# A change to a kernel

A Trainium2 kernel in raw Bass for eight cores. Each change is traced through the code before it is run; then its result is given, and at the end why.

## The inputs

From the reference program:

~~~python
kernel_name = 'mk_decoder_postln_d2_seqx_r4_b2f7f0'
~~~

The reference program's inputs, by name, type and shape, before any split over the cores:

~~~text
x: float32 [2, 1024, 256]
ctx_1024: float32 [2, 77, 256]
fside_1x16xSxS2_0: float32 [1, 16, 1024, 77]
mask_Bx1xSxS2_ik1: int32 [2, 1, 1024, 77]
L0_attn_gamma_h: float32 [256]
L0_attn_wq_h: float32 [256, 512]
L0_attn_wkv_h: float32 [256, 1024]
L0_attn_wo_h: float32 [512, 256]
L0_attn_ln_g: float32 [256]
L0_attn_ln_b: float32 [256]
L0_attn_wqkv_l: float32 [256, 1536]
L0_attn_wo_l: float32 [512, 256]
L0_attn_rt_q: float32 [256]
L0_attn_rt_kv: float32 [256]
L0_xattn_Wq: float32 [256, 256]
L0_xattn_bq: float32 [256]
L0_xattn_Wk: float32 [256, 256]
L0_xattn_bk: float32 [256]
L0_xattn_Wv: float32 [256, 256]
L0_xattn_bv: float32 [256]
L0_xattn_Wo: float32 [256, 256]
L0_ffn_fast_b: float32 [16, 16]
L0_ffn_w_fc: float32 [1024, 256]
L0_ffn_w_proj: float32 [256, 1024]
L0_ffn_u: float32 [1024, 16]
L0_ffn_v: float32 [16, 256]
L0_ffn_gate: float32 []
L1_attn_qkv_w: float32 [768, 256]
L1_attn_temperature: float32 [16, 1, 1]
L1_attn_proj_w: float32 [256, 256]
L1_attn_proj_b: float32 [256]
L1_xattn_w_out: float32 [256, 256]
L1_ffn_v_first: float32 [4, 512, 256]
L1_ffn_capital_shares: float32 [3]
L1_ffn_ln1_w: float32 [256]
L1_ffn_ln1_b: float32 [256]
L1_ffn_ln2_w: float32 [256]
L1_ffn_ln2_b: float32 [256]
L1_ffn_Wr: float32 [256, 256]
L1_ffn_Wv: float32 [256, 256]
L1_ffn_Wo: float32 [256, 256]
L1_ffn_Ws: float32 [256, 256]
L1_ffn_K_rwkv: float32 [2, 256, 1024]
L1_ffn_V_rwkv: float32 [2, 1024, 256]
L1_ffn_conf_rwkv: float32 [2, 256]
L1_ffn_W1: float32 [256, 256]
L1_ffn_W2: float32 [256, 256]
L1_ffn_W3: float32 [256, 256]
L1_ffn_conf_trans: float32 [256]
L1_ffn_w_diff: float32 [256]
L1_ffn_W_aff: float32 [256, 3]
L1_ffn_W_bridge: float32 [256, 256]
~~~

## The kernel

This version passes the check below. Parts that the changes do not touch are left out, as marked.

~~~python
from contextlib import ExitStack
import concourse.bass as bass
from concourse import mybir
F32 = mybir.dt.float32
FR = mybir.dt.float32r
BF16 = mybir.dt.bfloat16
I32 = mybir.dt.int32
ALU = mybir.AluOpType
ACT = mybir.ActivationFunctionType
AXX = mybir.AxisListType.X
P = 128
B, N, D = 2, 1024, 256
T = N // P
U = T // 2
DC = D // P
NC = 512
NH = N // NC
CORES = 8
CPB = CORES // B
NO = N // CPB
TO = NO // P
PAD = 64
NP = N + 2 * PAD
H0, DH = 8, 64
PAIRS = H0 * DH // P
NSEL = 256
KEYS = 256
H, DK = 16, 16
WIN = 64
S2 = 77
HG = 4
HID = 1024
HT = HID // P
RANK = 16
COMB = 6
ROWS = COMB * DK + 1
WP = PAIRS * (T + 2)
LEAD = 6
COMPARE_AFTER = (6, 10)
HIGH_AFTER = 26
EXPERT = ("Wr", "Wv", "Wo", "Ws", "W1", "W2", "W3")
NEG = -1.0e30
EPS = 1.0e-5
FIRST_CONSTS = 4
MASK_CONSTS = 10
CONSTS = 22
ONCE = 10
class Ring:
    def __init__(self, name, banks, full, free):
        self.name, self.banks, self.full, self.free = name, banks, full, free
    def bank(self, k):
        return self.banks[k % len(self.banks)]
def decoder(nc, a, out):
    ctx = ExitStack()
    with ctx:
        def sb(name, cols, dt=F32, parts=P):
            return ctx.enter_context(nc.sbuf_tensor(name, [parts] + list(cols), dt))
        def sem(name):
            return ctx.enter_context(nc.semaphore(name))
        X = sb("X", [T, D])
        with ExitStack() as space:
            OHT = space.enter_context(nc.sbuf_tensor("OHT", [P, NSEL // P, N], FR))
        XN = sb("XN", [T, D])
        XT = sb("XT", [2, DC, NP], FR)
        XO = sb("XO", [TO, D])
        XOT = sb("XOT", [DC, NO])
# ... lines 67 to 72 left out
        ctxT = sb("ctxT", [DC, S2])
        ctxV = sb("ctxV", [D], parts=S2)
# ... lines 75 to 81 left out
        headm = sb("headm", [8])
# ... lines 83 to 88 left out
        gatew = sb("gatew", [DC, 8])
        bvb = sb("bvb", [D], parts=S2)
        nhalf = sb("nhalf", [32])
        st = sb("st", [T, 6])
# ... lines 93 to 111 left out
        def overlay(name, off, cols):
            with ExitStack() as space:
                if off:
                    space.enter_context(nc.sbuf_tensor(f"before_{name}", [P, off], F32))
                return space.enter_context(nc.sbuf_tensor(name, [P] + list(cols), FR))
        XS = overlay("XS", 0, [2, T, D])
        OH = overlay("OH", 4096, [4, 2, NSEL])
# ... lines 119 to 128 left out
        SQ = overlay("SQ", 0, [NH, 2, HT, NC])
        wkv1P = overlay("wkv1P", 24576, [2, DC, 2 * D])
        R = sb("R", [34816])
        def r(off, *dims, parts=P):
            n = 1
            for d in dims:
                n *= d
            v = R[0:parts, off:off + n]
            if len(dims) == 2:
                return v.rearrange("p (a b) -> p a b", a=dims[0])
            if len(dims) == 3:
                return v.rearrange("p (a b c) -> p a b c", a=dims[0], b=dims[1])
            if len(dims) == 4:
                return v.rearrange("p (a b c d) -> p a b c d", a=dims[0], b=dims[1], c=dims[2])
            return v
        wqkv = r(0, DC, 3 * 512)
        E = r(0, 2, H0, KEYS)
        Srow = r(4096, 2, N)
        junk = R[:, 31232:33280].bitcast(BF16).rearrange("p (i n) -> p i n", i=4)
        PT = r(4096, 3, 4, P)
# ... lines 149 to 162 left out
        def hk(p):
            return r(12288 + 512 * p if p < 2 else 5632 + 512 * (p - 2), 2, KEYS)
# ... lines 165 to 169 left out
        sc1, hi1, lo1, hi2, lo2 = r(10240, HID), r(11264, HID), r(12288, HID), r(20736, D), r(20992, D)
        lr_v, lr_p, lr_fb, lr_u = r(26016, D, parts=RANK), r(26272, D, parts=RANK), r(26528, RANK, parts=RANK), r(26624, HID, parts=RANK)
        maskI = R[0:S2, 4096:5120].bitcast(I32)
        maskN = r(5120, N, parts=S2)
        oTx = r(15360, DC, N)
        AT = r(31744, 6, NC, parts=S2)
        hr = r(26624, 4, NC)
        sqf = r(28672, 2, NC)
        Y = r(29696, 2, D)
        KT = R[:, 0:8192].bitcast(BF16).rearrange("p (h n) -> p h n", h=H)
        QT = R[:, 8192:8192 + H * NO // 2].bitcast(BF16).rearrange("p (h n) -> p h n", h=H)
        V32 = r(16384, T, H, 32)
        Pb = r(20480, 4, 4, NO)
        QS = R[:, 20480:20480 + 776 * 4].bitcast(BF16).rearrange("p (r s h c) -> p r s h c", r=2, s=2, h=H)
        qkn = r(23584, 512)
        OTp = r(24576, 4, NO)
        OS = r(28672, NO)
        RC = r(29184, NO)
        r1 = r(29696, 512)
        qrest = r(30208, 512)
        junkf = r(30720, 2, D)
        wqkv1 = r(31232, DC, 3 * D)
        projp = r(32768, 4, D)
        kblk1 = r(0, DC, 8, S2)
        vpad1 = r(1232, H, 32, parts=S2)
        w_out = r(1744, DC, D)
        biasb = r(8192, TO, H, S2)
        SC = r(2256, TO, H, S2)
        PTx = r(11888, 2, H, P, parts=S2)
        oT1 = r(28672, DC, NO)
        XP = r(29696, TO, D)
        w7 = r(16384, 7, DC, D)
        Krw = r(20480, 2, DC, HID)
        Vrw = r(24576, 2, HT, D)
        SG = r(8192, DC, NO)
        G = r(9216, DC, NO)
        ST = r(10240, DC, NO)
        TT = r(11264, DC, NO)
        SS2 = r(12288, DC, NO)
        He = r(0, 2, HT, NO)
        PS = ctx.enter_context(nc.psum_tensor("PS", [P, 8, 512], F32))
        bk = [PS[:, i, :] for i in range(8)]
        def ring(name, banks):
            return Ring(name, banks, sem(f"{name}_full"), sem(f"{name}_free"))
        A = ring("act_bank", [bk[i] for i in (0, 1, 2, 3)])
        V = ring("dve_bank", [bk[i] for i in (4, 5, 6, 7)])
        SR = ring("score_bank", [bk[i] for i in (4, 5, 6, 7)])
        TR = ring("probT_bank", [bk[i] for i in (1, 2)])
        OR = ring("wout_bank", [bk[i] for i in (0, 3)])
        S1 = ring("self_bank", [PS[:, 2 * i:2 * i + 2, :] for i in range(3)])
        O1 = ring("sout_bank", [bk[6]])
        R1 = ring("den_bank", [bk[7]])
        ld_xT = sem("ld_xT")
        ld_wqkv = sem("ld_wqkv")
# ... lines 224 to 228 left out
        ld_wout = sem("ld_wout")
# ... lines 230 to 254 left out
        sqh_ready = sem("sqh_ready")
# ... lines 256 to 266 left out
        v_zero = sem("v_zero")
        vpad1_zero = sem("vpad1_zero")
        mask_ready = sem("mask_ready")
        masked = sem("masked")
        sq_ready = sem("sq_ready")
# ... lines 272 to 274 left out
        ot_ready = sem("ot_ready")
        kv1_ready = sem("kv1_ready")
        mx_ready = sem("mx_ready")
        sc_shift = sem("sc_shift")
# ... lines 279 to 289 left out
        marks = {}
# ... lines 291 to 301 left out
            def __init__(self, e):
                self.e, self.n, self.k = e, {}, 0
            def step(self):
                self.k += 1
                return 1
            def steps(self):
                return self.k
            def job(self, q):
                return self.n.get(q.name, 0)
            def bank(self, q):
                return q.bank(self.job(q) - 1)
            def take(self, q):
                self.n[q.name] = self.job(q) + 1
                return self.job(q)
            def claim(self, q):
                self.n[q.name] = self.job(q) + 1
                return self.job(q) > len(q.banks)
            def space(self, q):
                return self.job(q) - len(q.banks)
            def total(self, q, k=None):
                return self.job(q) if k is None else k
        def part(i, w, s, step=1, n=1):
            v = QS[:, i, w, :, 0:96].rearrange("p h (s d) -> p h s d", d=DK)
            return v[:, :, s] if n == 1 else v[:, :, s:s + step * (n - 1) + 1:step]
        def rep(v, n):
            return v.unsqueeze(2).to_broadcast([P, H, n, DK])
        def heads(buf, i):
            return buf[:, D * i:D * i + D].rearrange("p (h d) -> p h d", h=H)
        @block.tensor
        def _(pe):
# ... lines 332 to 335 left out
            def accumulate(dst, pairs, first=True, last=True):
                for i, (lhsT, rhs) in enumerate(pairs):
                    ins = mm(dst, lhsT, rhs, start=(first and i == 0), stop=(last and i == len(pairs) - 1))
                return ins
            def split3(wide, moving):
                return [(wide(0), moving(0)), (wide(0), moving(1)), (wide(1), moving(0))]
            def turn(u, src, q=V):
                xn[0] += 1
                pe.wait_ge(xn_ready, xn[0])
                if g.claim(q):
                    pe.wait_ge(q.free, g.space(q))
                s = g.bank(q)
                for c in range(DC):
                    for j in range(2):
                        ins = pe.transpose(s[:, 256 * c + P * j:256 * c + P * j + P],
                                           src[:, 2 * u + j, P * c:P * c + P], ident[:])
                ins.then_inc(q.full, 1)
                mark("turn", q)
            def await_turned():
                pe.wait_ge(V.free, g.total(V, marks["turn"][-1]))
            def turn_own(src):
                if g.claim(A):
                    pe.wait_ge(A.free, g.space(A))
                s = g.bank(A)
                for c in range(DC):
                    for j in range(TO):
                        ins = pe.transpose(s[:, NO * c + P * j:NO * c + P * j + P], src[:, j, P * c:P * c + P], ident[:])
                ins.then_inc(A.full, 1)
            def xo(c, t):
                return XOT[:, c, P * t:P * t + P]
            def xt(i, c, t):
                return XT[:, i, c, PAD + P * t:PAD + P * t + P]
            def xh(i, c, n):
                return XT[:, i, c, PAD + NC * n:PAD + NC * n + NC]
            def project(w, rhs):
                return [pair for c in range(DC) for pair in split3(lambda i: w(i, c), lambda i: rhs(i, c))]
            def mark(name, q):
                marks.setdefault(name, []).append(g.job(q))
            def routes(k):
                for n in range(NH):
                    if g.claim(A):
                        pe.wait_ge(A.free, g.space(A))
                    accumulate(g.bank(A), [(rtb[:, k, c], xT0[:, c, NC * n:NC * n + NC]) for c in range(DC)]).then_inc(A.full, 1)
                mark("srow", A)
# ... lines 380 to 473 left out
            def probs(k):
                i, p = k // PAIRS, k % PAIRS
                pe.wait_ge(e_norm, (k + 1))
                if g.claim(TR):
                    pe.wait_ge(TR.free, g.space(TR))
                s = g.bank(TR)
                for e in range(2):
                    for c in range(2):
                        ins = pe.transpose(s[:, P * (2 * e + c):P * (2 * e + c) + P],
                                           E[:, i % 2, 2 * p + e, P * c:P * c + P], ident[:])
                ins.then_inc(TR.full, 1)
# ... lines 485 to 498 left out
            def project_context():
                pe.wait_ge(SR.free, WP)
                pe.wait_ge(ld_once, 16 * ONCE)
                pe.wait_ge(ld_ctx, 32)
                if g.claim(V):
                    pe.wait_ge(V.free, g.space(V))
                s = g.bank(V)
                for m in range(DC):
                    accumulate(s[:, P * m:P * m + S2], [(xw[:, 1, c, P * m:P * m + P], ctxT[:, c]) for c in range(DC)])
                accumulate(s[0:S2, 256:512], [(ctxT[:, c], xw[:, 2, c]) for c in range(DC)]).then_inc(V.full, 1)
            wbank = [None]
            for k in range(-LEAD, WP + 1):
# ... lines 511 to 528 left out
            for u in range(U):
                if u == 2:
# ... lines 531 to 538 left out
                    mm(g.bank(V)[0:RANK, 0:D], lr_fb, lr_v, start=True, stop=True).then_inc(V.full, 1)
                    mark("lr", V)
                if u == 3:
                    pe.wait_ge(abs_sum, 2)
# ... lines 543 to 559 left out
                ins.then_inc(V.full, 1)
            mark("l0", V)
            turn(1, X)
            pe.wait_ge(V.free, g.total(V, marks["lr"][0]))
            for c in range(DC):
                for n in range(NH):
                    if g.claim(A):
                        pe.wait_ge(A.free, g.space(A))
                    mm(g.bank(A), lr_p[:, P * c:P * c + P], lr_u[:, NC * n:NC * n + NC], start=True, stop=True).then_inc(A.full, 1)
            mark("lowrank", A)
            pe.wait_ge(xw0_split, 1)
            for n in range(NH):
                await_turned()
                for m in range(DC):
# ... lines 574 to 579 left out
                    accumulate(s, project(lambda i, c: xw0[:, i, c, P * m:P * m + P], lambda i, c: xh(i, c, n))).then_inc(V.full, 1)
                    mark("q", V)
            pe.wait_ge(kb_split, 1)
            slot = [None]
            mark("silu", A)
            def silu_scores(k):
                n, h = k // H, k % H
                if g.claim(A):
                    pe.wait_ge(A.free, g.space(A))
                s = g.bank(A)
                accumulate(s[0:S2], split3(lambda i: kbP[:, i, h // 8, h % 8],
                                           lambda i: (qH, qL)[i][:, h // 8, NC * n:NC * n + NC])).then_inc(A.full, 1)
            def silu_out(k):
                h = k % H
                if k % 8 == 0:
                    if g.claim(V):
                        pe.wait_ge(V.free, g.space(V))
                    slot[0] = g.bank(V)
                pe.wait_ge(masked, (k + 1))
                j = 32 * ((h % 8) // 2)
                ins = mm(slot[0][j:j + 32, :], vpad0[:, h], AT[:, k % 6], start=(h % 2 == 0), stop=(h % 2 == 1))
                if k % 8 == 7:
                    ins.then_inc(V.full, 1)
            for k in range(NH * H + 4):
                if k < NH * H:
                    silu_scores(k)
                if k >= 4:
                    silu_out(k - 4)
            mark("xout", V)
            pe.wait_ge(V.free, g.total(V))
            for u in range(U):
# ... lines 611 to 621 left out
            for n in range(NH):
                await_turned()
                for m in range(HT):
                    if n == 0 and m == 2:
                        turn(2, X)
                        turn(3, X)
                    if g.claim(A):
                        pe.wait_ge(A.free, g.space(A))
                    s = g.bank(A)
                    accumulate(s, project(lambda i, c: W1P[:, i, c, P * m:P * m + P], lambda i, c: xh(i, c, n))).then_inc(A.full, 1)
                    mark("relu", A)
            own_turned = []
            for u in range(U):
                if u == U - 1:
                    turn(0, X)
                if g.claim(V):
                    pe.wait_ge(V.free, g.space(V))
                s = g.bank(V)
                pe.wait_ge(sq_ready, (HT * (u // 2 + 1)))
                for j in range(2):
                    q = P * (2 * (u % 2) + j)
                    ins = accumulate(s[:, D * j:D * j + D], [(SQ[:, u // 2, i, k, q:q + P], W2P[:, k]) for k in range(HT) for i in range(2)])
                ins.then_inc(V.full, 1)
            for u in range(1, U):
                turn(u, X)
            pe.wait_ge(wkv1_split, 2)
            def split_T(i):
                pe.wait_ge(qs_ready, (i + 1))
                src = QS[:, i % 2, 1] if i < T else QS[:, i - T, 0]
                for hh in range(2):
                    if g.claim(A):
                        pe.wait_ge(A.free, g.space(A))
                    s = g.bank(A).bitcast(BF16)
                    for h in range(8):
                        ins = pe.transpose(s[0:ROWS, P * h:P * h + P], src[:, 8 * hh + h], identb[:])
                    ins.then_inc(A.full, 1)
                mark("split", A)
            def project_kv(t):
                pe.wait_ge(V.free, g.total(V, marks["turn"][t // 2 - U]))
                if g.claim(V):
                    pe.wait_ge(V.free, g.space(V))
                accumulate(g.bank(V), project(lambda i, c: xt(i, c, t), lambda i, c: wkv1P[:, i, c])).then_inc(V.full, 1)
                mark("qk", V)
            def project_q():
                pe.wait_ge(ld_wqkv1, 16)
                pe.wait_ge(ld_w1, 16 * (H + 1))
                pe.wait_ge(A.free, g.total(A, own_turned[0]))
                if g.claim(V):
                    pe.wait_ge(V.free, g.space(V))
                s = g.bank(V)
                for j in range(TO):
                    ins = accumulate(s[:, D * j:D * j + D], [(xo(c, j), wqkv1[:, c, 0:D]) for c in range(DC)])
                ins.then_inc(V.full, 1)
                mark("qk", V)
            for t in range(T + TO + 2):
                if t < T:
# ... lines 678 to 687 left out
            pe.wait_ge(V.free, g.total(V))
            units = [(hg, kt) for hg in range(HG) for kt in range(T)]
            def self_scores(k):
                hg, kt = units[k]
                if g.claim(S1):
                    pe.wait_ge(S1.free, g.space(S1))
                s = g.bank(S1).rearrange("p b (e n) -> p (b e) n", e=2)
                for j in range(4):
                    h = 4 * hg + j
                    ins = mm(s[:, j], KT[0:ROWS, h, P * kt:P * kt + P], QT[0:ROWS, h], start=True, stop=True)
                ins.then_inc(S1.full, 1)
            def self_out(k):
# ... lines 700 to 708 left out
                if kt == T - 1:
                    ins.then_inc(O1.full, 1)
                mark("pb", S1)
            def spread(i):
                pe.wait_ge(O1.free, g.total(O1, i + 1))
                if g.claim(R1):
                    pe.wait_ge(R1.free, g.space(R1))
                mm(g.bank(R1)[:, 0:NO], selden[:], OS, start=True, stop=True).then_inc(R1.full, 1)
            self_scores(0)
            self_scores(1)
            for k in range(len(units)):
                if k + 2 < len(units):
                    self_scores(k + 2)
                self_out(k)
                if k % T == 2 and k > T:
                    spread(k // T - 1)
            spread(HG - 1)
            pe.wait_ge(S1.free, g.total(S1))
            pe.wait_ge(ot_ready, HG)
            if g.claim(V):
                pe.wait_ge(V.free, g.space(V))
            s = g.bank(V)
            for j in range(TO):
                ins = accumulate(s[:, D * j:D * j + D], [(OTp[:, k, P * j:P * j + P], projp[:, k]) for k in range(4)])
            ins.then_inc(V.full, 1)
            mark("self", V)
            pe.wait_ge(xn_ready, 4 * U + 1)
            turn_own(XO)
            pe.wait_ge(A.free, g.total(A))
            pe.wait_ge(kv1_ready, 1)
            def cross_scores(t):
                for m in range(DC):
                    for hh in range(2):
                        if g.claim(V):
                            pe.wait_ge(V.free, g.space(V))
                        s = g.bank(V)
                        mm(s[:, 0:4 * S2], xo(m, t), kblk1[:, m, 4 * hh:4 * hh + 4].rearrange("p h k -> p (h k)"),
                           start=True, stop=True).then_inc(V.full, 1)
            def cross_probs(t):
                for i in range(4):
                    pe.wait_ge(en_ready, 2 * t + i // 2 + 1)
                    if g.claim(A):
                        pe.wait_ge(A.free, g.space(A))
                    s = g.bank(A)
                    for h in range(4):
                        ins = pe.transpose(s[0:S2, P * h:P * h + P], SC[:, t, 4 * i + h], ident[:])
                    ins.then_inc(A.full, 1)
                mark("cp", A)
            def cross_values(t):
                pe.wait_ge(A.free, g.total(A, marks["cp"][t]))
                if g.claim(V):
                    pe.wait_ge(V.free, g.space(V))
                s = g.bank(V)
                for h in range(H):
                    m, j = h // 8, 32 * ((h % 8) // 2)
                    ins = mm(s[j:j + 32, P * m:P * m + P], vpad1[:, h], PTx[:, t, h], start=(h % 2 == 0), stop=(h % 2 == 1))
                ins.then_inc(V.full, 1)
            cross_scores(0)
# ... lines 767 to 776 left out
            for j in range(TO):
                ins = accumulate(s[:, D * j:D * j + D], [(oT1[:, c, P * j:P * j + P], w_out[:, c]) for c in range(DC)])
            ins.then_inc(V.full, 1)
            mark("cross", V)
            Wr, Wv, Wo, Ws, W1, W2, W3 = range(7)
            def wide(q, w, src):
                if g.claim(q):
                    pe.wait_ge(q.free, g.space(q))
                s = g.bank(q)
                for m in range(DC):
                    ins = accumulate(s[:, NO * m:NO * m + NO], [(w7[:, w, c, P * m:P * m + P], src(c)) for c in range(DC)])
                ins.then_inc(q.full, 1)
            def own(c):
                return XOT[:, c]
# ... lines 791 to 794 left out
            wide(A, Wr, own)
            mark("sg", A)
            wide(V, Wv, own)
            wide(A, Ws, own)
            mark("st", A)
            pe.wait_ge(V.free, g.total(V))
            if g.claim(V):
# ... lines 802 to 807 left out
            wide(A, W2, lambda c: ST[:, c])
            mark("ss2", A)
            pe.wait_ge(xn_ready, 4 * U + 4)
            turn_own(XN)
            pe.wait_ge(A.free, g.total(A))
            pe.wait_ge(ld_exp, 64)
            for x in range(2):
                for i in range(HT // 2):
# ... lines 816 to 821 left out
                    ins.then_inc(A.full, 1)
                    mark("expert_relu", A)
            if g.claim(V):
                pe.wait_ge(V.free, g.space(V))
# ... lines 826 to 830 left out
            for x in range(2):
# ... lines 832 to 837 left out
                ins.then_inc(V.full, 1)
            mark("expert", V)
            pe.wait_ge(tt_ready, 1)
            if g.claim(V):
# ... lines 842 to 845 left out
            ins.then_inc(V.full, 1)
            mark("end", V)
            pe.wait_ge(V.free, g.total(V))
            pe.wait_ge(A.free, g.total(A))
        @block.sync
        def _(sp):
            g = Eng(sp)
            for u in range(U):
                sp.dma_start(X[:, 2 * u:2 * u + 2], a["x"][256 * u:256 * u + 256, :].rearrange("(t p) d -> p t d", p=P)).then_inc(ld_x[u], 16)
            for dst, src in (
                (cols[:, 12:13], a["gate"].partition_broadcast(P)),
# ... lines 857 to 863 left out
                (xw[:, 2], a["Wv0"].rearrange("(c p) n -> p c n", p=P)),
                (xw[:, 3], a["Wo0"].rearrange("(c p) n -> p c n", p=P)),
            ):
                sp.dma_start(dst, src).then_inc(ld_once, 16)
            sp.wait_ge(pt_used, WP)
            sp.dma_start(W1T, a["w_fcT"].rearrange("(c p) n -> p c n", p=P)).then_inc(ld_fc, 16)
            sp.dma_start(W2T, a["w_projT"].rearrange("(c p) n -> p c n", p=P)).then_inc(ld_proj, 16)
            for dst, src in ((lr_v, a["v"]), (lr_u, a["uT"]), (lr_fb, a["fbT"])):
                sp.dma_start(dst, src).then_inc(ld_low, 16)
            sp.wait_ge(V.full, g.total(V, marks["l0"][0]))
            sp.dma_start(maskI, a["maskT"]).then_inc(ld_mask, 16)
            sp.wait_ge(V.full, g.total(V, marks["xout"][0]))
            sp.wait_ge(ffn_w_ready, 2)
            sp.dma_start(wqkv1, a["qkv1T"].rearrange("(c p) n -> p c n", p=P)).then_inc(ld_wqkv1, 16)
            sp.wait_ge(projp_zero, 1)
            for h in range(H):
                sp.dma_start(projp[32 * (h % HG):32 * (h % HG) + DK, h // HG], a["projT"][DK * h:DK * h + DK, :]).then_inc(ld_w1, 16)
            sp.dma_start(projp[DK:DK + 1, 0], a["proj_b"]).then_inc(ld_w1, 16)
            sp.wait_ge(V.full, g.total(V, marks["self"][0]))
            sp.dma_start(w_out, a["w_out"].rearrange("(c p) n -> p c n", p=P)).then_inc(ld_wout, 16)
            for t in range(TO):
                sp.dma_start(biasb[:, t], a["fside"][:, P * t:P * t + P, :].rearrange("h q k -> q h k")).then_inc(ld_bias[t], 16)
            for w in EXPERT:
                sp.dma_start(w7[:, EXPERT.index(w)], a[w].rearrange("(c p) n -> p c n", p=P)).then_inc(ld_w7, 16)
            for x in range(2):
                sp.dma_start(Krw[:, x], a["K_rwkv"][x].rearrange("(c p) n -> p c n", p=P)).then_inc(ld_exp, 16)
                sp.dma_start(Vrw[:, x], a["V_rwkv"][x].rearrange("(c p) n -> p c n", p=P)).then_inc(ld_exp, 16)
            sp.wait_ge(xn_ready, 4 * U + 5)
            sp.dma_start(out.rearrange("(t p) d -> p t d", p=P), XO[:]).then_inc(st_out, 16)
            sp.wait_ge(st_out, 16)
        @block.gpsimd
        def _(pool):
            steps = [0]
            def seq(ins):
                steps[0] += 1
                ins.then_inc(const_ready, 1)
                pool.wait_ge(const_ready, steps[0])
            def sel(ap, op, fill, base, pattern, cm):
                seq(pool.affine_select(out=ap, in_=ap, compare_op=op, fill=fill, base=base, pattern=pattern,
                                       channel_multiplier=cm))
            seq(pool.memset(ones[:], 1.0))
# ... lines 905 to 910 left out
            def rstd_unit(u=None):
                k = norm[0]
                norm[0] += 1
                u = k % U if u is None else u
                pool.wait_ge(ve_ready, (k + 1))
                pool.tensor_tensor(rstd[:, 2 * u:2 * u + 2], ve[:, 2 * u:2 * u + 2], nhalf[:, 0:2], ALU.pow).then_inc(rstd_ready, 1)
# ... lines 917 to 934 left out
            seq(pool.memset(selden[:], 0.0))
            sel(selden[:].rearrange("p (g m) -> p g m", g=4), ALU.not_equal, 1.0, -DK, [[-32, 4], [0, 32]], 1)
            seq(pool.memset(headm[:], 1.0))
            sel(headm[:], ALU.is_ge, 0.0, 0, [[-DK, 8]], 1)
            sel(headm[:], ALU.is_ge, 0.0, DK - 1, [[DK, 8]], -1)
            seq(pool.iota(iota[:], pattern=[[1, NSEL]], base=0, channel_multiplier=0,
                          allow_small_or_imprecise_dtypes=True))
# ... lines 942 to 947 left out
            pool.wait_ge(A.full, g.total(A, marks["turn"][U - 1]))
            pool.tensor_tensor(xs, X[:], rn0[:].unsqueeze(2).to_broadcast([P, T, D]), ALU.mult).then_inc(xs_plain, 1)
            pool.wait_ge(xs_plain, 1)
            pool.wait_ge(xs_high, T)
# ... lines 952 to 959 left out
            for k in range(WP):
                pool.wait_ge(rs_ready, (k + 1))
                i, h = k // PAIRS, 2 * (k % PAIRS)
                pool.tensor_tensor(E[:, i % 2, h:h + 2], E[:, i % 2, h:h + 2],
                                         rs[:, i % 2, h:h + 2].unsqueeze(2).to_broadcast([P, 2, KEYS]), ALU.mult).then_inc(e_norm, 1)
                if k == 4:
                    pool.wait_ge(ld_wheavy, 64)
# ... lines 967 to 982 left out
            def next_w(ins, n):
                ins.then_inc(w_step, 1)
                pool.wait_ge(w_step, n)
            def wide1(v):
                return v.unsqueeze(1).to_broadcast([P, DC, HID])
            pool.wait_ge(cmp_ready, 1)
            next_w(pool.tensor_tensor(above1, above1, W1T, ALU.subtract), 3)
            next_w(pool.tensor_tensor(above1, above1, wide1(sc1), ALU.mult), 4)
            pool.wait_ge(cmp_ready, 2)
            pool.tensor_tensor(W2P[:], above2, W2T, ALU.subtract).then_inc(ffn_w_ready, 1)
            pool.wait_ge(ffn_w_ready, 1)
            pool.wait_ge(A.free, g.total(A, marks["lowrank"][0]))
            next_w(pool.tensor_tensor(above1, above1, lowrank, ALU.add), 5)
            pool.wait_ge(w1_high, 1)
            pool.tensor_tensor(W1P[:, 1], above1, W1P[:, 0].bitcast(F32), ALU.subtract).then_inc(ffn_w_ready, 1)
            for u in range(U):
                rstd_unit()
            pool.wait_ge(V.full, g.total(V, marks["xout"][0]))
            pool.memset(projp, 0.0).then_inc(projp_zero, 1)
            pool.wait_ge(ld_wqkv1, 16)
            next_w(pool.tensor_copy(wkv1P[:, 0], wqkv1[:, :, D:3 * D]), 6)
            pool.tensor_tensor(wkv1P[:, 1], wqkv1[:, :, D:3 * D], wkv1P[:, 0].bitcast(F32), ALU.subtract).then_inc(wkv1_split, 2)
            pool.wait_ge(A.full, g.total(A, marks["relu"][-1]))
            pool.memset(V32[:, :, :, DK + 1:32], 0.0).then_inc(v_zero, 1)
            pool.memset(V32[:, :, :, DK:DK + 1], 1.0).then_inc(v_zero, 1)
            for u in range(U):
                rstd_unit()
            for i in range(T + 1):
                cols_i = slice(i, i + 1) if i < T else slice(T, T + TO)
                pool.wait_ge(ssq_ready, i + 1 if i < T else T + TO)
                pool.tensor_scalar(rqk[:, cols_i], ssq[:, cols_i], 1e-24, None, ALU.max).then_inc(pool_step, 1)
                pool.wait_ge(pool_step, i + 1)
                pool.tensor_tensor(rqk[:, cols_i], rqk[:, cols_i], nhalf[:, cols_i], ALU.pow).then_inc(rqk_ready, 1)
                if i >= 1:
                    pool.wait_ge(mid_ready, i)
                    k = (i - 1) % 2
                    pool.tensor_tensor(part(k, 1, 5), heads(r1, k), part(k, 1, 3), ALU.subtract).then_inc(qs_ready, 1)
            pool.wait_ge(R1.full, HG)
            pool.memset(vpad1, 0.0).then_inc(vpad1_zero, 1)
            rstd_unit(0)
            for k in range(2 * TO):
                t, half = k // 2, slice(8 * (k % 2), 8 * (k % 2) + 8)
                pool.wait_ge(mx_ready, k + 1)
                pool.tensor_tensor(SC[:, t, half], SC[:, t, half], mx[:, t, half].unsqueeze(2).to_broadcast([P, 8, S2]), ALU.subtract).then_inc(sc_shift, 1)
            rstd_unit(0)
            rstd_unit(0)
            rstd_unit(0)
            pool.tensor_tensor(XO[:], XO[:], XP, ALU.add).then_inc(x2_ready, 1)
            rstd_unit(0)
            assert norm[0] == 4 * U + 5, norm[0]
        @block.scalar
        def _(act):
            g = Eng(act)
            act.dma_start(cols[:, 14:26], a["vecB"]).then_inc(ld_routes, 16)
            act.dma_start(cols[:, 0:10], a["vecA"]).then_inc(ld_routes, 16)
            act.dma_start(xT0, a["xT"].rearrange("(c p) n -> p c n", p=P)).then_inc(ld_xT, 16)
            act.dma_start(wqkv, a["wqkv_l"].rearrange("(c p) n -> p c n", p=P)).then_inc(ld_wqkv, 16)
            act.dma_start(ctxT[:], a["ctxT"].rearrange("(c p) n -> p c n", p=P)).then_inc(ld_ctx, 16)
            act.dma_start(ctxV[:], a["ctx"]).then_inc(ld_ctx, 16)
            def evac_own(scale=None, bias=None):
                act.wait_ge(A.full, g.take(A))
                s = g.bank(A).rearrange("p (c n) -> p c n", c=DC)
                for c in range(DC):
                    if scale is None:
                        ins = act.activation(XOT[:, c], s[:, c], ACT.Copy)
                    else:
                        ins = act.activation(XOT[:, c], s[:, c], ACT.Identity, scale=cols[:, scale + c:scale + c + 1],
                                             bias=cols[:, bias + c:bias + c + 1])
                ins.then_inc(A.free, 1)
            turned = [0]
            def evac_scaled(u):
                act.wait_ge(A.full, g.take(A))
                s = g.bank(A).rearrange("p (c n) -> p c n", c=DC)
                if u >= 2:
                    act.wait_ge(xt_ready, u - 1)
                for plain in (True, False):
                    for c in range(DC):
                        dst = xy[:, u % 2, c] if plain else XT[:, 0, c, PAD + 256 * u:PAD + 256 * u + 256]
                        ins = act.activation(dst, s[:, c], ACT.Identity, scale=cols[:, c:c + 1], bias=cols[:, 2 + c:3 + c])
                ins.then_inc(A.free, 1)
            def evac_T(u):
                k = turned[0]
                turned[0] += 1
                job = marks["turn"][U + k]
                act.wait_ge(V.full, job)
                act.activation(XT[:, 0, :, PAD + 256 * u:PAD + 256 * u + 256],
                               V.bank(job - 1).rearrange("p (c n) -> p c n", c=DC), ACT.Copy).then_inc(xth_ready, 1)
# ... lines 1070 to 1121 left out
            def window_exp(k):
                i, p = k // PAIRS, k % PAIRS
                if i >= 2:
                    act.wait_ge(TR.full, g.total(TR, k + 1 - 2 * PAIRS))
                act.wait_ge(SR.full, g.take(SR))
                s = g.bank(SR).rearrange("p (e k) -> p e k", e=2)
                act.wait_ge(nm_ready, (k + 1))
                for e in range(2):
                    h = 2 * p + e
                    ins = act.activation(E[:, i % 2, h], s[:, e], ACT.Exp, scale=DH ** -0.5,
                                         bias=nm[:, i % 2, h:h + 1], accum_out=sm[:, i % 2, h:h + 1])
                ins.then_inc(SR.free, 1)
            def window_out(i):
                g.take(OR)
                act.wait_ge(pt_used, PAIRS * (i + 1))
                s = g.bank(OR).rearrange("p (m q) -> p m q", m=PAIRS)
                if i < T:
                    if i >= 1:
                        act.wait_ge(ot_low, i)
                    act.activation(oTs, s, ACT.Copy)
                    act.activation(oTH[:, :, P * i:P * i + P], s, ACT.Copy).then_inc(OR.free, 1)
                else:
                    act.activation(hqT[:, :, P * (i - T):P * (i - T) + P], s, ACT.Copy).then_inc(OR.free, 1)
# ... lines 1145 to 1171 left out
            for k in range(NH * H):
                act.wait_ge(A.full, g.take(A))
                s = g.bank(A)
                if k >= 6:
                    act.wait_ge(masked, (k - 5))
                act.activation(AT[:, k % 6], s[0:S2], ACT.Silu, scale=DK ** -0.5).then_inc(A.free, 1)
                if k == HIGH_AFTER:
                    act.wait_ge(w_step, 5)
# ... lines 1180 to 1196 left out
            def squares(t):
                act.wait_ge(V.full, g.total(V, marks["qk"][t]))
                s = V.bank(marks["qk"][t] - 1)
                for w in range(1 if t < T else TO):
                    k = t + w
                    if k >= 2:
                        act.wait_ge(ssq_ready, (k - 1))
                    act.activation(junkf[:, k % 2], s[:, D * w:D * w + D], ACT.Square, accum_out=ssq[:, k:k + 1]).then_inc(ssq_ready, 1)
            def split_evac(i):
                for hh in range(2):
                    act.wait_ge(A.full, g.take(A))
                    s = g.bank(A).bitcast(BF16).rearrange("p (h n) -> p h n", h=8)
                    if i < T:
                        dst = KT[0:ROWS, 8 * hh:8 * hh + 8, P * i:P * i + P]
                    else:
                        dst = QT[0:ROWS, 8 * hh:8 * hh + 8, P * (i - T):P * (i - T) + P]
                    act.activation(dst, s[0:ROWS], ACT.Copy).then_inc(A.free, 1)
# ... lines 1214 to 1227 left out
            for k in range(2 * TO):
                t, half = k // 2, slice(8 * (k % 2), 8 * (k % 2) + 8)
                act.wait_ge(sc_shift, k + 1)
                act.activation(SC[:, t, half], SC[:, t, half], ACT.Exp, scale=DK ** -0.5).then_inc(sc_exp, 1)
            for t in range(TO):
                for i in range(4):
# ... lines 1234 to 1249 left out
        def _(dve):
            tt, ts, stt = dve.tensor_tensor, dve.tensor_scalar, dve.scalar_tensor_tensor
            g = Eng(dve)
            def done(ins):
                ins.then_inc(dve_step, g.step())
                dve.wait_ge(dve_step, g.steps())
            unit = [0]
            def stats(u, q=None, of=X, to=None, scale=None):
                x = of[:, 2 * u:2 * u + 2]
                to = of if to is None else to
                if q is not None:
                    dve.wait_ge(q.full, g.take(q))
                    s = g.bank(q).rearrange("p (t d) -> p t d", t=2)
                    if scale is None:
                        tt(to[:, 2 * u:2 * u + 2], s, x, ALU.add).then_inc(q.free, 1)
                        dve.wait_ge(q.free, g.total(q))
                    else:
                        tt(Y, s, scale[:].unsqueeze(1).to_broadcast([P, 2, D]), ALU.mult).then_inc(q.free, 1)
                        dve.wait_ge(q.free, g.total(q))
                        tt(to[:, 2 * u:2 * u + 2], Y, x, ALU.add).then_inc(dve_step, g.step())
                        dve.wait_ge(dve_step, g.steps())
                for j in range(2):
                    ins = dve.bn_stats(st[:, 2 * u + j], to[:, 2 * u + j])
                ins.then_inc(dve_step, g.step())
                dve.wait_ge(dve_step, g.steps())
                for j in range(2):
                    ins = dve.bn_aggr(mv[:, 2 * u + j], st[:, 2 * u + j])
                ins.then_inc(dve_step, g.step())
                dve.wait_ge(dve_step, g.steps())
                ts(ve[:, 2 * u:2 * u + 2], mv[:, 2 * u:2 * u + 2, 1], EPS, None, ALU.add).then_inc(ve_ready, 1)
            def normalise(u, dst, src=X):
                unit[0] += 1
                dve.wait_ge(rstd_ready, (unit[0]))
                for t in (2 * u, 2 * u + 1):
                    ins = ts(dst[:, t], src[:, t], mv[:, t, 0:1], rstd[:, t:t + 1], ALU.subtract, ALU.mult)
                ins.then_inc(xn_ready, 1)
            def split_scaled(u):
                dve.wait_ge(A.free, g.total(A, marks["turn"][u]))
                tt(XT[:, 1, :, PAD + 256 * u:PAD + 256 * u + 256], xy[:, u % 2],
                   XT[:, 0, :, PAD + 256 * u:PAD + 256 * u + 256].bitcast(F32), ALU.subtract).then_inc(xt_ready, 1)
            turned = [0]
            def split_T(u):
                turned[0] += 1
                g.take(V)
                dve.wait_ge(xth_ready, turned[0])
                tt(XT[:, 1, :, PAD + 256 * u:PAD + 256 * u + 256], g.bank(V).rearrange("p (c n) -> p c n", c=DC),
                   XT[:, 0, :, PAD + 256 * u:PAD + 256 * u + 256].bitcast(F32), ALU.subtract).then_inc(V.free, 1)
# ... lines 1297 to 1327 left out
            def scrap(n):
                if len(scraps) >= 4:
                    dve.wait_ge(dve_step, (scraps[-4]))
                scraps.append(g.k + 1)
                return junk[:, (len(scraps) - 1) % 4, 0:n]
# ... lines 1333 to 1367 left out
            def window_max(k):
                i, p = k // PAIRS, k % PAIRS
                dve.wait_ge(SR.full, g.total(SR, k + 1))
                s = SR.bank(k).rearrange("p (e k) -> p e k", e=2)
                dve.tensor_reduce(mx[:, i % 2, 2 * p:2 * p + 2], s, AXX, ALU.max).then_inc(dve_step, g.step())
                dve.wait_ge(dve_step, g.steps())
                ts(nm[:, i % 2, 2 * p:2 * p + 2], mx[:, i % 2, 2 * p:2 * p + 2], -(DH ** -0.5), None,
                         ALU.mult).then_inc(nm_ready, 1)
            def window_sum(k):
                i, p = k // PAIRS, k % PAIRS
                dve.wait_ge(SR.free, g.total(SR, k + 1))
                dve.reciprocal(rs[:, i % 2, 2 * p:2 * p + 2], sm[:, i % 2, 2 * p:2 * p + 2]).then_inc(rs_ready, 1)
# ... lines 1380 to 1413 left out
            def halves(lo, hi, scale):
                ts(hi, scale, 0.5, None, ALU.mult)
                ts(lo, scale, -0.5, None, ALU.mult).then_inc(dve_step, g.step())
                dve.wait_ge(dve_step, g.steps())
            def scales(u):
                if u == 2:
                    for n in range(NH):
                        dve.wait_ge(V.full, g.take(V))
                        ts(sc1[:, NC * n:NC * n + NC], g.bank(V), 1.0 / D, 1e-5, ALU.mult, ALU.max).then_inc(V.free, 1)
                    dve.wait_ge(V.full, g.take(V))
                    ts(lr_p, g.bank(V)[0:RANK, 0:D], cols[0:RANK, 12:13], None, ALU.mult).then_inc(V.free, 1)
                if u == 3:
                    dve.wait_ge(V.full, g.take(V))
                    ts(sc2[:], g.bank(V)[:, 0:D], 1.0 / HID, 1e-5, ALU.mult, ALU.max).then_inc(V.free, 1)
            def low_query(n, m):
                g.take(V)
                dve.wait_ge(qh_ready, DC * n + m + 1)
                cut = slice(NC * n, NC * n + NC)
                stt(qL[:, m, cut], g.bank(V), cols[:, 6 + m:7 + m], qH[:, m, cut].bitcast(F32), ALU.add, ALU.subtract).then_inc(V.free, 1)
            def compare(i):
                w, above, hi, lo = ((W1T, above1, hi1, lo1), (W2T, above2, hi2, lo2))[i // 2]
                rows = DC if i < 2 else HT
                if i % 2 == 0:
                    halves(lo, hi, (sc1, sc2[:])[i // 2])
                    tt(above, w, hi.unsqueeze(1).to_broadcast([P, rows, hi.shape[1]]), ALU.is_gt)
                else:
                    tt(w, w, lo.unsqueeze(1).to_broadcast([P, rows, lo.shape[1]]), ALU.is_lt).then_inc(cmp_ready, 1)
            def between_turns():
                compare(0)
                low_query(0, 0)
# ... lines 1444 to 1480 left out
            for i in range(2):
                dve.tensor_copy(QS[:, i, 0, :, 96:97], negc[:].unsqueeze(2))
                ins = dve.memset(QS[:, i, 1, :, 96:97], 1.0)
            ins.then_inc(dve_step, g.step())
            for t in range(T + 1):
# ... lines 1486 to 1488 left out
                if t < T:
# ... lines 1490 to 1493 left out
                    ts(part(i, 1, 0, 1, 3), rep(x, 3), rqk[:, t:t + 1], None, ALU.mult).then_inc(dve_step, g.step())
                    dve.tensor_copy(V32[:, t, :, 0:DK], heads(s, 1))
                    dve.wait_ge(dve_step, g.steps())
                    stt(rest, x, rqk[:, t:t + 1], part(i, 1, 0), ALU.mult, ALU.subtract).then_inc(V.free, 1)
                    dve.wait_ge(V.free, g.total(V))
                    dve.tensor_copy(part(i, 1, 3, 1, 2), rep(rest, 2)).then_inc(mid_ready, 1)
                else:
                    for j in range(TO):
                        ins = stt(heads(qkn, j), heads(s, j), rqk[:, T + j:T + j + 1],
                                  tinv[:].unsqueeze(2).to_broadcast([P, H, DK]), ALU.mult, ALU.mult)
                    ins.then_inc(V.free, 1)
                    dve.wait_ge(V.free, g.total(V))
                    for j in range(TO):
                        x, rest = heads(qkn, j), heads(r1, j)
                        done(dve.tensor_copy(part(j, 0, 1, 2, 3), rep(x, 3)))
                        done(tt(rest, x, part(j, 0, 1), ALU.subtract))
                        done(dve.tensor_copy(part(j, 0, 2, 2, 2), rep(rest, 2)))
                        dve.wait_ge(qs_ready, T)
                        tt(part(j, 0, 0), rest, part(j, 0, 2), ALU.subtract).then_inc(qs_ready, 1)
            for hg in range(HG):
                if hg:
                    dve.wait_ge(ot_ready, hg)
                dve.wait_ge(O1.full, g.take(O1))
                dve.tensor_copy(OS, g.bank(O1)[:, 0:NO]).then_inc(O1.free, 1)
                dve.wait_ge(R1.full, g.take(R1))
                dve.reciprocal(RC, g.bank(R1)[:, 0:NO]).then_inc(R1.free, 1)
                dve.wait_ge(R1.free, g.total(R1))
                tt(OTp[:, hg], OS, RC, ALU.mult).then_inc(ot_ready, 1)
            dve.wait_ge(vpad1_zero, 1)
            for m in range(DC):
                tt(kblk1[:, m], ctxT[:, m].unsqueeze(1).to_broadcast([P, 8, S2]),
                   headm[:].unsqueeze(2).to_broadcast([P, 8, S2]), ALU.mult)
            v = ctxV[:].rearrange("p (i e d) -> p i e d", e=2, d=DK)
            vp = vpad1.rearrange("p (i e) c -> p i e c", e=2)
            for e in range(2):
                ins = dve.tensor_copy(vp[:, :, e, DK * e:DK * e + DK], v[:, :, e])
            ins.then_inc(kv1_ready, 1)
            stats(0, V, XO)
            normalise(0, XO, XO)
            def cross_max(k):
                t, half = k // 2, slice(8 * (k % 2), 8 * (k % 2) + 8)
                dve.wait_ge(ld_bias[t], 16)
                for i in range(2 * (k % 2), 2 * (k % 2) + 2):
                    dve.wait_ge(V.full, g.take(V))
                    s = g.bank(V)[:, 0:4 * S2].rearrange("p (h k) -> p h k", h=4)
                    tt(SC[:, t, 4 * i:4 * i + 4], s, biasb[:, t, 4 * i:4 * i + 4], ALU.add).then_inc(V.free, 1)
                dve.wait_ge(V.free, g.total(V))
                dve.tensor_reduce(mx[:, t, half], SC[:, t, half], AXX, ALU.max).then_inc(mx_ready, 1)
            def cross_norm(k):
                t, half = k // 2, slice(8 * (k % 2), 8 * (k % 2) + 8)
                dve.wait_ge(sc_exp, k + 1)
                done(dve.tensor_reduce(sm[:, t, half], SC[:, t, half], AXX, ALU.add))
                done(dve.reciprocal(rs[:, t, half], sm[:, t, half]))
                tt(SC[:, t, half], SC[:, t, half], rs[:, t, half].unsqueeze(2).to_broadcast([P, 8, S2]), ALU.mult).then_inc(en_ready, 1)
            for k in range(2 * TO + 2):
                if k < 2 * TO:
# ... lines 1550 to 1566 left out
            def shares():
# ... lines 1568 to 1574 left out
                def step(ins):
                    ins.then_inc(dve_step, g.step())
                    dve.wait_ge(dve_step, g.steps())
                step(tt(bids[:], conf, cap[:].unsqueeze(1).to_broadcast([P, TO, 3]), ALU.mult))
                step(tt(bids[:], bids[:], lg[:, :, 3:4].to_broadcast([P, TO, 3]), ALU.mult))
                step(tt(bids[:], bids[:], lg[:, :, 4:7], ALU.add))
                b0, b1, b2 = (bids[:, :, i:i + 1] for i in range(3))
# ... lines 1582 to 1616 left out
def kernel(**inputs):
# ... lines 1618 to 1621 left out
    def a(name):
        return _np.asarray(inputs[name])
    def columns(*names):
        return _np.concatenate([a(n).reshape(DC, P).T for n in names], 1)
    shared = {
# ... lines 1627 to 1636 left out
        "qkv1T": a("L1_attn_qkv_w").T, "temp": a("L1_attn_temperature").reshape(H), "projT": a("L1_attn_proj_w").T,
        "proj_b": a("L1_attn_proj_b").reshape(1, D), "w_out": a("L1_xattn_w_out"),
        "capital": a("L1_ffn_capital_shares"), "Wr": a("L1_ffn_Wr"), "Wv": a("L1_ffn_Wv"),
        "Wo": a("L1_ffn_Wo"), "Ws": a("L1_ffn_Ws"), "K_rwkv": a("L1_ffn_K_rwkv"), "V_rwkv": a("L1_ffn_V_rwkv"),
# ... lines 1641 to 1644 left out
    for core in range(CORES):
# ... lines 1646 to 1655 left out
    for name, x in maps[0].items():
        aps[name[3:-5]] = nc.dram_tensor(name, x.shape, _mybir.dt.from_np(x.dtype), kind="ExternalInput").ap()
    out = nc.dram_tensor("out_0_dram", (NO, D), F32, kind="ExternalOutput").ap()
# ... lines 1659 to 1662 left out
~~~

## The check

Each version is built for the chip and then run in the instruction-level simulator with its race detector on. The run must end, and the outputs must be finite and agree with the reference within bounds. A version can fail by a data race, a semaphore race, a deadlock, NaN or inf, wrong values, a read of memory that it has not written, or a refusal by the build. The simulator fills memory that was never written with NaN and refuses most reads of bytes that still belong to an earlier tile. The race detector takes semaphore waits and drains, with what follows from them, as order. Queue order serves between TensorE's matmuls and transposes, except in the row-tile case below; on another engine it does not order a compute instruction's write after an earlier compute instruction's read, whatever the distance. It also counts as data races, when nothing orders them, two engines on one PSUM bank and 32-partition quadrant, reads included; two matmuls from different row tiles of one tiling mode into one bank and quadrant; and two Pool instructions in which different Q7 cores both read or both write the same 16 partitions, the cores being counted from each operand's start partition. A wait on an engine's compute instruction covers its earlier compute instructions. Most reads of SBUF or PSUM bytes last written under another tensor's name are refused, padding included.

## Change 1, to the kernel above

~~~diff
--- before.py
+++ after.py
@@ -190,12 +190,12 @@
         junkf = r(30720, 2, D)
         wqkv1 = r(31232, DC, 3 * D)
         projp = r(32768, 4, D)
-        kblk1 = r(0, DC, 8, S2)
-        vpad1 = r(1232, H, 32, parts=S2)
-        w_out = r(1744, DC, D)
-        biasb = r(8192, TO, H, S2)
+        biasb = r(10240, TO, H, S2)
+        w_out = r(12704, DC, D)
+        kblk1 = r(13216, DC, 8, S2)
+        vpad1 = r(14448, H, 32, parts=S2)
         SC = r(2256, TO, H, S2)
-        PTx = r(11888, 2, H, P, parts=S2)
+        PTx = r(4720, 2, H, P, parts=S2)
         oT1 = r(28672, DC, NO)
         XP = r(29696, TO, D)
         w7 = r(16384, 7, DC, D)
@@ -735,7 +735,7 @@
             pe.wait_ge(xn_ready, 4 * U + 1)
             turn_own(XO)
             pe.wait_ge(A.free, g.total(A))
-            pe.wait_ge(kv1_ready, 1)
+            pe.wait_ge(kv1_ready, 4)
             def cross_scores(t):
                 for m in range(DC):
                     for hh in range(2):
@@ -879,10 +879,10 @@
             for h in range(H):
                 sp.dma_start(projp[32 * (h % HG):32 * (h % HG) + DK, h // HG], a["projT"][DK * h:DK * h + DK, :]).then_inc(ld_w1, 16)
             sp.dma_start(projp[DK:DK + 1, 0], a["proj_b"]).then_inc(ld_w1, 16)
-            sp.wait_ge(V.full, g.total(V, marks["self"][0]))
             sp.dma_start(w_out, a["w_out"].rearrange("(c p) n -> p c n", p=P)).then_inc(ld_wout, 16)
             for t in range(TO):
                 sp.dma_start(biasb[:, t], a["fside"][:, P * t:P * t + P, :].rearrange("h q k -> q h k")).then_inc(ld_bias[t], 16)
+            sp.wait_ge(V.full, g.total(V, marks["self"][0]))
             for w in EXPERT:
                 sp.dma_start(w7[:, EXPERT.index(w)], a[w].rearrange("(c p) n -> p c n", p=P)).then_inc(ld_w7, 16)
             for x in range(2):
@@ -1002,6 +1002,15 @@
             pool.wait_ge(ld_wqkv1, 16)
             next_w(pool.tensor_copy(wkv1P[:, 0], wqkv1[:, :, D:3 * D]), 6)
             pool.tensor_tensor(wkv1P[:, 1], wqkv1[:, :, D:3 * D], wkv1P[:, 0].bitcast(F32), ALU.subtract).then_inc(wkv1_split, 2)
+            pool.memset(vpad1, 0.0).then_inc(vpad1_zero, 1)
+            for m in range(DC):
+                pool.tensor_tensor(kblk1[:, m], ctxT[:, m].unsqueeze(1).to_broadcast([P, 8, S2]),
+                                   headm[:].unsqueeze(2).to_broadcast([P, 8, S2]), ALU.mult).then_inc(kv1_ready, 1)
+            v = ctxV[:].rearrange("p (i e d) -> p i e d", e=2, d=DK)
+            vp = vpad1.rearrange("p (i e) c -> p i e c", e=2)
+            pool.wait_ge(vpad1_zero, 1)
+            for e in range(2):
+                pool.tensor_copy(vp[:, :, e, DK * e:DK * e + DK], v[:, :, e]).then_inc(kv1_ready, 1)
             pool.wait_ge(A.full, g.total(A, marks["relu"][-1]))
             pool.memset(V32[:, :, :, DK + 1:32], 0.0).then_inc(v_zero, 1)
             pool.memset(V32[:, :, :, DK:DK + 1], 1.0).then_inc(v_zero, 1)
@@ -1017,8 +1026,6 @@
                     pool.wait_ge(mid_ready, i)
                     k = (i - 1) % 2
                     pool.tensor_tensor(part(k, 1, 5), heads(r1, k), part(k, 1, 3), ALU.subtract).then_inc(qs_ready, 1)
-            pool.wait_ge(R1.full, HG)
-            pool.memset(vpad1, 0.0).then_inc(vpad1_zero, 1)
             rstd_unit(0)
             for k in range(2 * TO):
                 t, half = k // 2, slice(8 * (k % 2), 8 * (k % 2) + 8)
@@ -1519,15 +1526,6 @@
                 dve.reciprocal(RC, g.bank(R1)[:, 0:NO]).then_inc(R1.free, 1)
                 dve.wait_ge(R1.free, g.total(R1))
                 tt(OTp[:, hg], OS, RC, ALU.mult).then_inc(ot_ready, 1)
-            dve.wait_ge(vpad1_zero, 1)
-            for m in range(DC):
-                tt(kblk1[:, m], ctxT[:, m].unsqueeze(1).to_broadcast([P, 8, S2]),
-                   headm[:].unsqueeze(2).to_broadcast([P, 8, S2]), ALU.mult)
-            v = ctxV[:].rearrange("p (i e d) -> p i e d", e=2, d=DK)
-            vp = vpad1.rearrange("p (i e) c -> p i e c", e=2)
-            for e in range(2):
-                ins = dve.tensor_copy(vp[:, :, e, DK * e:DK * e + DK], v[:, :, e])
-            ins.then_inc(kv1_ready, 1)
             stats(0, V, XO)
             normalise(0, XO, XO)
             def cross_max(k):
~~~

### Trace

1. The diff, hunk by hunk.
   - Views of `R`: `biasb` moves 8192 to 10240, `w_out` 1744 to 12704, `kblk1` 0 to 13216, `vpad1` 1232 to 14448, and `PTx` 11888 to 4720.
   - PE: the wait on `kv1_ready` goes from 1 to 4.
   - SP: the wait on `marks["self"][0]` moves below the `w_out` and `biasb` loads, so those loads follow the `projp` loads directly.
   - Pool, after `wkv1_split`: it gains the `vpad1` memset, two `kblk1` products and two `vpad1` copies, four of them incrementing `kv1_ready`.
   - Pool, later: the `R1.full` wait and the old memset go.
   - DVE: the `vpad1_zero` wait and the old building of `kblk1` and `vpad1` go.

2. Sizes of the new views. `NO` is 1024/4 = 256, `TO` is 2, `DC` is 2, `S2` is 77, `H` is 16. In 4-byte words per partition:
   - `biasb` is 2·16·77 = 2464, at 10240..12704.
   - `w_out` is 512, at 12704..13216.
   - `kblk1` is 2·8·77 = 1232, at 13216..14448.
   - `vpad1` is 512, at 14448..14960.
   - `PTx` is 2·16·128 = 4096, at 4720..8816.
   - `SC` keeps 2256..4720.

   None of these overlap each other, and all are inside the 34816 words of `R`. No storage is added.

3. Does the new place collide with self-attention of the second layer? `KT` is 0..8192. `QT` takes 16·256/2 = 2048 words, so 8192..10240. `V32` is 16384..20480, `Pb` and `QS` start at 20480, `OTp` is 24576..25600, `wqkv1` starts at 31232 and `projp` at 32768. The range 10240..14960 is free of those names, which closes the question for that phase only.

4. The loads and builds now happen earlier than that phase, so who owns those words while the first layer's FFN runs? `SQ = overlay("SQ", 0, [NH, 2, HT, NC])`. `overlay` allocates inside `with ExitStack() as space` and returns from inside it, so the space is released at once. `wkv1P = overlay("wkv1P", 24576, ...)` follows and is released the same way, then `R = sb("R", [34816])`. With offset 0, `SQ` starts where `R` starts.

   Its size is 2·2·8·512 = 16384 words, so `SQ` covers `R` words 0..16384. `V32` beginning at exactly 16384 and `wkv1P` lying at 24576..26624 agree with this. All of 10240..14960 is therefore inside `SQ`.

5. Which elements are they? The flat index is 8192·n + 4096·i + 512·k + column.
   - `biasb` at 10240 is n=1, i=0, k=4, and it ends within n=1, i=1, k=0.
   - `w_out` at 12704 is n=1, i=1, k=0, column 416.
   - `kblk1` at 13216 is n=1, i=1, k=1, column 416.
   - `vpad1` ends at 14960, which is n=1, i=1, k=5, column 112.

   PE reads these: for u=2 and u=3, `SQ[:, u // 2, i, k, q:q + P]` with i in 0..1 and k in 0..7. So the second half of the squares is live in these words.

6. Does any wait put the Pool writes after the squares are consumed? Pool waits `pool.wait_ge(V.full, g.total(V, marks["xout"][0]))`, sets `projp` to zero, waits `ld_wqkv1`, and makes the two halves of `wkv1P`. It then issues `pool.memset(vpad1, 0.0)` and the products. The mark `xout` is taken before the FFN's `relu` jobs.

   The next FFN wait, `pool.wait_ge(A.full, g.total(A, marks["relu"][-1]))`, stands after the new block. Even that one does not cover the squares in these words or the W2 products. Nothing puts the new writes behind the reads of `SQ`.

7. Could the writes instead be ordered ahead of the squares? The new instructions increment only `vpad1_zero` and `kv1_ready`. The first is waited on by Pool alone. The second is waited on by PE with `pe.wait_ge(kv1_ready, 4)`, far after the FFN.

   A later Pool increment could carry the order, since a wait on an engine's compute instruction covers its earlier compute instructions. The next are `v_zero` and the `rstd_ready` of the following `rstd_unit()` calls, and all of them follow the wait on the last `relu` job. The `rstd_unit` calls need `ve_ready`, which comes from statistics of the FFN output, made after `SQ` is read.

   The lines of ACT and DVE that write `SQ` are left out. Pool's printed lines after the `xout` wait contain no write of `SQ`, so its writers are on other engines, and no printed increment lies between the new block and them. No order exists in either direction for `kblk1` and `vpad1`.

8. The same test for SP. The removed cover is `sp.wait_ge(V.full, g.total(V, marks["self"][0]))`, which was far past the FFN. The last waits now ahead of `w_out` and `biasb` are the `xout` mark, `ffn_w_ready` at 2 and `projp_zero` at 1. All of these can be met while the `relu` jobs are running.

   The earlier DMAs on the queue are not waited on, and the Trainium skill's DMA page states that two DMAs through one engine are not ordered except by a completion semaphore. `ld_wout` and `ld_bias` are for consumers in cross-attention. The DMA writes to 10240..13216 are thus also unordered with the squares of n=1.

9. What follows on either schedule? If the squares land last, `kblk1` and `w_out` hold squares, and later reads through `R` touch bytes last written under `SQ`. If the new writes land last, PE reads `SQ` bytes last written under `R`. In both cases the second of two unordered writes on the same bytes comes before such a read, so the race is met first.

10. Remaining places.
   - The count of `kv1_ready` is `DC` = 2 products plus 2 copies = 4, matching the wait.
   - `pool.wait_ge(vpad1_zero, 1)` orders the memset before the copies. The two copies use disjoint columns.
   - All operands start at partition 0 and are in SBUF, which Pool may read and write; its cores keep their own partitions.
   - `ctxT` and `ctxV` on Pool: PE waits `ld_ctx` 32 in `project_context`, long before the `xout` jobs that Pool waits on, so the loads are covered.
   - `headm` was made through `seq`, which waits.
   - Dropping `R1.full` leaves the following `rstd_unit(0)` guarded by `ve_ready`.
   - `PTx` at 4720..8816 overlies `KT` and part of `QT`. PE issues the cross transposes after the self-attention matmuls, and their fill passes `A.full` to the copies, which closes that overlap.

11. Forecast. The counts and later lifetimes are consistent. The deciding fault is that the early Pool and DMA writes fall in words 10240..14960, which `SQ` also owns during the FFN, with no wait in either direction. This holds on every schedule. A refused read of bytes under the other name is a second fault behind it. A data race is the expected first failure.

Verdict before the run: it fails with a data race (chance of passing: 3 in 100).

### Result

The version failed with a data race.

~~~text
RaceCondition: Single-core race (core 0)
WRITE(SQ) without proper synchronization with prior op WRITE(R) that updates ld_wout to 16, but this WRITE only waited on ld_wout >= 0. The prior op is SDMA packets on HWDGE queue of SP (qSPDynamicHW) engines 0,1,2,3,4,5,6,7,8,9,10,11,12,13,14,15 (#38 on engine 0).
Prior Instruction I-2693 :  SP DMACopy out=[dt.float32@R_set+12704:[[34816, 128], [256, 2], [1, 256]]] in=[dt.float32@in_w_out_dram_set:[[256, 128], [32768, 2], [1, 256]]] queue=qSPDynamicHW mode=Copy oob_is_err=True cce_op=AluOpType.bypass single_packet=False ant_dge_precooked=True  update:S[ld_wout]+=16
Current Instruction I-4646 : DVE TensorTensor wait:S[sqh_ready]>=9 out=[dt.float32r@SQ_set+12288:[[16384, 128], [1, 512]]] in=[dt.float32@R_set+28672:[[34816, 128], [1, 512]], dt.float32@SQ_set+8192:[[16384, 128], [1, 512]]] op=AluOpType.subtract  update:S[sq_ready]++1
~~~

## Trying a fix

Steps 5 and 8 found it: I-2693 loads `w_out` at 12704 while DVE's I-4646 writes `SQ` 12288..12800. Both SP loads and step 6's Pool block need PE's last `SQ` read complete; `turn(1, X)` follows it. Pool must first issue the `rstd_unit()` calls that this turn needs.

~~~diff
--- before.py
+++ after.py
@@ -880,4 +880,5 @@
                 sp.dma_start(projp[32 * (h % HG):32 * (h % HG) + DK, h // HG], a["projT"][DK * h:DK * h + DK, :]).then_inc(ld_w1, 16)
             sp.dma_start(projp[DK:DK + 1, 0], a["proj_b"]).then_inc(ld_w1, 16)
+            sp.wait_ge(V.full, g.total(V, marks["turn"][1 - U]))
             sp.dma_start(w_out, a["w_out"].rearrange("(c p) n -> p c n", p=P)).then_inc(ld_wout, 16)
             for t in range(TO):
@@ -1003,4 +1004,10 @@
             next_w(pool.tensor_copy(wkv1P[:, 0], wqkv1[:, :, D:3 * D]), 6)
             pool.tensor_tensor(wkv1P[:, 1], wqkv1[:, :, D:3 * D], wkv1P[:, 0].bitcast(F32), ALU.subtract).then_inc(wkv1_split, 2)
+            pool.wait_ge(A.full, g.total(A, marks["relu"][-1]))
+            pool.memset(V32[:, :, :, DK + 1:32], 0.0).then_inc(v_zero, 1)
+            pool.memset(V32[:, :, :, DK:DK + 1], 1.0).then_inc(v_zero, 1)
+            for u in range(U):
+                rstd_unit()
+            pool.wait_ge(V.full, g.total(V, marks["turn"][1 - U]))
             pool.memset(vpad1, 0.0).then_inc(vpad1_zero, 1)
             for m in range(DC):
@@ -1012,9 +1019,4 @@
             for e in range(2):
                 pool.tensor_copy(vp[:, :, e, DK * e:DK * e + DK], v[:, :, e]).then_inc(kv1_ready, 1)
-            pool.wait_ge(A.full, g.total(A, marks["relu"][-1]))
-            pool.memset(V32[:, :, :, DK + 1:32], 0.0).then_inc(v_zero, 1)
-            pool.memset(V32[:, :, :, DK:DK + 1], 1.0).then_inc(v_zero, 1)
-            for u in range(U):
-                rstd_unit()
             for i in range(T + 1):
                 cols_i = slice(i, i + 1) if i < T else slice(T, T + TO)
~~~

The mark of `turn(1, X)` comes after all W2 products, so its `V.full` count covers every read of `SQ`, and `sq_ready` carries the writes. Pool has issued all four `rstd_unit()` calls by then, and SP the `projp` loads, so no cycle appears. `kv1_ready` still reaches 4. The remaining risk is a left-out user of words 10240..14960 or of the new `PTx` place, judged small. Chance of passing: 85 in 100.

The patched version passed the check.

The run confirms a cure in the simulator; the patched version was not run on a chip. SP's loads and Pool's block now follow PE's last read of `SQ`, so both give up their overlap with the second half of the FFN and keep the place ahead of self-attention's end. The count taken is that of `turn(1, X)`, one job later than the last product. No run tested the Pool hunk alone. That DVE is the last writer behind `sq_ready` rests partly on left-out lines.

## Why change 1 failed

A write to words that another name used before needs to be ordered behind the earlier reads and writes of them; the message reports a write of `SQ` that is not ordered behind the DMA's write of `R`. Before the change `w_out` at 1744 and `biasb` at 8192 also lay in `SQ`. The `marks["self"][0]` wait protected the loads, and `R1.full` the Pool memset. A chip could be harmed too: the Trainium skill's DMA page says data has landed only at the full completion count, which the subtract does not wait for.

The trace in hindsight. The forecast was right. Steps 4, 5 and 8 decided it: the overlay, the element arithmetic and the removed wait.

Step 7 is false in part: statistics "made after `SQ` is read". The first unit's need only the u=0 product, which reads `SQ[:, 0]`; u=2 and u=3 read the n=1 half later. Its "No order exists in either direction" for the Pool block is likely also false for the u=3 reads: `turn(0, X)` ahead of that product waits for `xn_ready`, which comes from a `normalise`, and that waits for the `rstd_ready` that Pool gives after the block. The calls of `normalise` are left out here. For the rest the step rests on left-out writers of `SQ`.

The result settles the overlay and the DMA race. The Pool block as a second race is likely but was not named; the patched version has it no more, as the block now follows a `V.full` wait behind the last W2 product. Step 10's `PTx` closing leaned on left-out copies; the pass agrees with it.

To carry over. When a load or build is moved earlier in a kernel whose buffers share one region, list every name laid over those words, overlays included, and check that a remaining wait covers the last reads and writes of each earlier use.
